# A change to a kernel

A Trainium2 kernel in raw Bass. Each change is traced through the code before it is run; then its result is given, and at the end why.

## The inputs

From the reference program:

~~~python
kernel_name = 'mk_macaron_d2_jaxref_r8_2c658b'
~~~

The reference program's inputs, by name, type and shape:

~~~text
L0_attn_x: float32 [8, 512, 128]
L0_attn_ln_gamma: float32 [128]
L0_attn_ln_beta: float32 [128]
L0_attn_in_proj_w: float32 [128, 512]
L0_attn_conv_w: float32 [256, 4]
L0_attn_conv_b: float32 [256]
L0_attn_x_proj_w: float32 [256, 40]
L0_attn_dt_proj_w: float32 [8, 256]
L0_attn_dt_proj_b: float32 [256]
L0_attn_A_log: float32 [256, 16]
L0_attn_D: float32 [256]
L0_attn_out_proj_w: float32 [256, 128]
L0_attn_glu_w: float32 [128, 256]
L0_attn_glu_b: float32 [256]
L0_ffn_W_gate: float32 [128, 8]
L0_ffn_W1: float32 [8, 128, 512]
L0_ffn_b1: float32 [8, 512]
L0_ffn_W2: float32 [8, 512, 128]
L0_ffn_b2: float32 [8, 128]
L1_attn_Wqkv: float32 [384, 128]
L1_attn_bqkv: float32 [384]
L1_attn_Wout: float32 [128, 128]
L1_attn_bout: float32 [128]
L1_ffn_w1s: float32 [128, 512]
L1_ffn_w2s: float32 [128, 512]
L1_ffn_w3s: float32 [512, 128]
L1_ffn_W1: float32 [8, 128, 512]
L1_ffn_W2: float32 [8, 128, 512]
L1_ffn_W3: float32 [8, 512, 128]
L1_ffn_Wg: float32 [128, 8]
~~~

## The kernel

This version passes the check below. Parts that the changes do not touch are left out, as marked.

~~~python
from contextlib import ExitStack
import numpy as np
import concourse.bass as bass
from concourse import mybir
F32 = mybir.dt.float32
F32R = mybir.dt.float32r
ALU = mybir.AluOpType
ACT = mybir.ActivationFunctionType
AX = mybir.AxisListType
NSEQ, SEQ, D = 8, 512, 128
P = 128
NT = SEQ // P
EPS = 1e-5
E = 8
HID = 512
# ... lines 16 to 20 left out
HG = 4
# ... lines 22 to 26 left out
        self.sem, self.base, self.unit = sem, base, unit
        self.place = {name: k + 1 for k, name in enumerate(steps)}
    def at(self, rnd, step=None):
        k = self.place[step] if step is not None else 1
        return self.base + self.unit * (rnd * len(self.place) + k)
# ... lines 32 to 68 left out
def transposes(eng, out, src, ident):
    for k in range(NT):
        x = eng.transpose(out[:, k * P:(k + 1) * P], src[:, k, :], ident[:])
    return x
def three(eng, out, ahi, alo, bhi, blo):
    eng.matmul(out, ahi, bhi, start=True, stop=False)
    eng.matmul(out, ahi, blo, start=False, stop=False)
    return eng.matmul(out, alo, bhi, start=False, stop=True)
def consts(nc, S, sb):
    C = dict(ident=sb("ident", [P, P]), eps=sb("eps", [P, 1]), one=sb("one", [P, 1]), pow2=sb("pow2", [P, E]))
    zeroed = S.count("ident_zeroed")
    def pool(eng):
        eng.memset(C["ident"][:], 0.0).then_inc(zeroed.sem)
        eng.wait_ge(zeroed.sem, zeroed.at(0))
        eng.affine_select(out=C["ident"][:], in_=C["ident"][:], compare_op=ALU.not_equal, fill=1.0,
                          base=0, pattern=[[-1, P]], channel_multiplier=1)
        eng.memset(C["one"][:], 1.0)
        eng.memset(C["eps"][:], EPS)
        for e in range(E):
            eng.memset(C["pow2"][:, e:e + 1], float(1 << (E - 1 - e)))
    with nc.Block() as block:
        block.gpsimd(pool)
    return C
# ... lines 92 to 94 left out
class Bank:
    def __init__(self, psum):
        self.psum, self.free = psum, None
    def wait(self, eng):
        if self.free is not None:
            eng.wait_ge(*self.free)
class Side:
    def __init__(self, eng, pieces, places, back=-1):
        self.eng, self.pieces, self.places, self.back, self.begun = eng, pieces, places, back, {}
# ... lines 104 to 118 left out
def ffn0_up(nc, S, sb, w, raw):
    W = dict(up_hi=sb("up_hi", [P, E, HID], F32R), up_lo=sb("up_lo", [P, E, HID], F32R), dn=sb("dn", [P, E, HC, D]), wg=sb("wg", [P, E]),
             b1=sb("b1", [P, E, HC]), b1_rows=sb("b1_rows", [E * HC, P]), b2=sb("b2", [E, D]))
    W["small"] = S.dma("f0_small_loaded", 1, ("wg", "b1", "b2"))
# ... lines 123 to 127 left out
    def sync_small(eng):
        eng.dma_start(W["wg"][:], w["gate"]).then_inc(W["small"].sem, 16)
# ... lines 130 to 145 left out
def ffn0(S, C, sb, W, tag, x_at, x_ready, acc, acc_ready, hbank, ybank, HB, YB, XB, late=0):
    NJ, NR, LEAD = E * HC, 3, 2
    END = NSEQ * NJ
    T = ln_tiles(sb, tag)
    xn, xT = sb("xn" + tag, [P, NT, D]), sb("xT" + tag, [P, SEQ])
    xT_hi = [sb(f"xT_hi{p}" + tag, [P, SEQ], F32R) for p in range(2)]
    xT_lo = [sb(f"xT_lo{p}" + tag, [P, SEQ], F32R) for p in range(2)]
    lg, top = sb("lg" + tag, [P, NT, E]), sb("top" + tag, [P, NT, 8])
# ... lines 154 to 158 left out
    pd = S.count(n + "_prep_dve", NSEQ, ("stats", "mv", "rs", "out", "lo", "lg", "top", "sel", "sub", "pick", "sum", "rec", "mk"))
    pa = S.count(n + "_prep_act", NSEQ, ("sd", "xT", "hi", "exp"))
    pp = S.count(n + "_prep_pe", NSEQ, ("T", "gate"))
# ... lines 162 to 166 left out
    def prep_pe(eng, s):
        q = s % 2
        eng.wait_ge(pd.sem, pd.at(s, "out"))
        XB.wait(eng)
        transposes(eng, XB.psum, xn, C["ident"]).then_inc(pp.sem)
        XB.free = (pd.sem, pd.at(s, "lo"))
        yield
        eng.wait_ge(pa.sem, pa.at(s, "xT"))
        if s == 0:
            eng.wait_ge(W["small"].sem, W["small"].at(0, "b2"))
        XB.wait(eng)
        for k in range(NT):
            x = eng.matmul(XB.psum[:, k * E:(k + 1) * E], xT[:, k * P:(k + 1) * P], W["wg"][:], start=True, stop=True)
        x.then_inc(pp.sem)
        XB.free = (pd.sem, pd.at(s, "lg"))
        yield
    def prep_act(eng, s):
        q = s % 2
        eng.wait_ge(pd.sem, pd.at(s, "mv"))
        root(eng, T, C["eps"]).then_inc(pa.sem)
        yield
        if s >= 1:
            eng.wait_ge(pp.sem, pp.at(s - 1, "gate"))
        eng.wait_ge(pp.sem, pp.at(s, "T"))
        eng.copy(xT[:], XB.psum[:]).then_inc(pa.sem)
# ... lines 192 to 194 left out
        eng.copy(xT_hi[q][:], XB.psum[:]).then_inc(pa.sem)
        yield
        eng.wait_ge(pd.sem, pd.at(s, "sub"))
        eng.activation(ex[:], lg[:], ACT.Exp).then_inc(pa.sem)
        yield
    def prep_dve(eng, s):
# ... lines 201 to 210 left out
        if s >= 1:
            eng.wait_ge(pp.sem, pp.at(s - 1, "T"))
        eng.wait_ge(pd.sem, pd.at(s, "rs"))
        normed(eng, T, xn, x_at(s)).then_inc(pd.sem)
        yield
        eng.wait_ge(pa.sem, pa.at(s, "hi"))
        eng.tensor_tensor(xT_lo[q][:], XB.psum[:], xT_hi[q][:].bitcast(F32), ALU.subtract).then_inc(pd.sem)
        yield
        eng.wait_ge(pp.sem, pp.at(s, "gate"))
        eng.tensor_copy(lg[:], XB.psum[:, 0:NT * E].rearrange("p (k e) -> p k e", e=E)).then_inc(pd.sem)
        yield
        eng.wait_ge(pd.sem, pd.at(s, "lg"))
        eng.memset(T["tick"][:], 0.0)
        for k in range(NT):
            x = eng.max(top[:, k, :], lg[:, k, :])
        x.then_inc(pd.sem)
        yield
        second, first = top[:, :, 1:2].to_broadcast([P, NT, E]), top[:, :, 0:1].to_broadcast([P, NT, E])
        eng.wait_ge(pd.sem, pd.at(s, "top"))
        eng.tensor_tensor(sel[:], lg[:], second, ALU.is_ge).then_inc(pd.sem)
        yield
        eng.wait_ge(pd.sem, pd.at(s, "sel"))
        eng.tensor_tensor(lg[:], lg[:], first, ALU.subtract).then_inc(pd.sem)
# ... lines 234 to 244 left out
        eng.scalar_tensor_tensor(mk[q][:], ex[:], 0.5 / E, den[:, :, None].to_broadcast([P, NT, E]), ALU.mult, ALU.mult).then_inc(pd.sem)
        yield
    def pe(eng):
        side = Side(eng, prep_pe, PREP_PE)
        for v in SLOTS:
            if 0 <= v < END:
                s, j = divmod(v, NJ)
                e, c = divmod(j, HC)
                H, h, q = HB[hbank(v)], slice(c * P, (c + 1) * P), s % 2
# ... lines 254 to 257 left out
                H.wait(eng)
                three(eng, H.psum[:], W["up_hi"][:, e, h], W["up_lo"][:, e, h], xT_hi[q][:], xT_lo[q][:]).then_inc(up_done.sem)
                H.free = (relu.sem, relu.at(v))
            if LEAD <= v < END + LEAD:
# ... lines 262 to 264 left out
                Y, r = YB[ybank(J // HC)], J % NR
                if s == 0 and c == 0:
                    eng.wait_ge(W["dn_ld"][e].sem, W["dn_ld"][e].at(0))
                if c == 0:
                    Y.wait(eng)
                eng.wait_ge(relu.sem, relu.at(J))
                for k in range(NT):
                    t = slice(k * P, (k + 1) * P)
                    x = eng.matmul(Y.psum[:, t], hf[r][:, t], W["dn"][:, e, c, :], start=c == 0 and k == 0, stop=c == HC - 1 and k == NT - 1, skip_group_check=True)
                x.then_inc(y_done.sem)
                if c == HC - 1:
                    Y.free = (acc_done.sem, acc_done.at(J // HC))
            s, j = divmod(v, NJ)
            if 0 <= s < NSEQ and j == 2:
                eng.wait_ge(pd.sem, pd.at(s, "mk"))
                XB.wait(eng)
                for k in range(NT):
                    x = eng.transpose(XB.psum[0:E, k * P:(k + 1) * P], mk[s % 2][:, k, :], C["ident"][:])
                x.then_inc(bias_p.sem)
                XB.free = (bias_a.sem, bias_a.at(s))
            if 0 <= s < NSEQ and j == 4:
                XB.wait(eng)
                for k in range(NT):
                    x = eng.matmul(XB.psum[:, k * P:(k + 1) * P], mkT[:, k * P:(k + 1) * P], W["b2"][:], start=True, stop=True)
                x.then_inc(bias_p.sem)
                XB.free = (bias_d.sem, bias_d.at(s))
            side.step(v)
            yield
    def act(eng):
        side = Side(eng, prep_act, PREP_ACT)
        for v in SLOTS:
            s, j = divmod(v, NJ)
            if 0 <= v < END:
# ... lines 298 to 303 left out
                eng.activation(hf[v % NR][:], HB[hbank(v)].psum[:], ACT.Relu, bias=W["b1"][:, e, c:c + 1]).then_inc(relu.sem)
                if j == 3:
# ... lines 306 to 308 left out
                    eng.copy(mkT[:], XB.psum[0:E, :]).then_inc(bias_a.sem)
            side.step(v)
            yield
    def dve(eng):
        side = Side(eng, prep_dve, PREP_DVE)
        for v in SLOTS:
            J = v - LEAD - late
            s, j = divmod(J, NJ)
            if 0 <= J < END:
                e, c = divmod(j, HC)
                q = s % 2
                if c == HC - 1:
# ... lines 321 to 328 left out
                    Y = YB[ybank(J // HC)].psum
# ... lines 330 to 332 left out
                if j == HC:
                    eng.wait_ge(bias_p.sem, bias_p.at(s, "mm"))
                    eng.wait_ge(acc_done.sem, acc_done.at(s * E))
                    eng.tensor_tensor(acc[q][:], acc[q][:], XB.psum[:].rearrange("p (k d) -> p k d", d=D), ALU.add).then_inc(bias_d.sem)
# ... lines 337 to 343 left out
def mamba(S, C, sb, a, x_at, x_ready, o, o_free, rows_dram, DH, XM):
# ... lines 345 to 349 left out
    T = ln_tiles(sb, "_m")
# ... lines 351 to 356 left out
    xn, xm, skip = sb("xn_m", [P, NT, D]), sb("xm_m", [P, NT, D]), two("skip", [P, NT, D])
# ... lines 358 to 369 left out
    zeroed = S.count("m_zeroed", 1, ("ones", "one_r", "xi", "b_hi", "b_lo"))
    rows_T, a_exp = S.count("m_rows_turned"), S.count("m_a_exp")
    ready = S.count("m_consts_ready", 1, ("cols", "a"))
    pd = S.count("m_prep_dve", NSEQ, ("stats", "mv", "rs", "out", "skip", "stats2", "mv2", "rs2", "out2", "h", "c00", "c10", "c01", "c11", "c02", "c12", "c03", "c13",
                                      "sp0", "du0", "sp1", "du1"))
    pa = S.count("m_prep_act", NSEQ, ("sd", "sd2", "e0", "e1", "e2", "e3", "u0", "u1", "x", "v0", "a0", "x0", "v1", "a1", "x1", "l0", "l1"))
    pp = S.count("m_prep_pe", NSEQ, ("T", "in0", "in1", "in2", "in3", "x", "dt0", "dt1"))
# ... lines 377 to 403 left out
    def spread(eng, tile, s, k, ld):
        eng.dma_start(tile[:], rows_dram[s % 2][k:k + 1, :].to_broadcast([P, SEQ])).then_inc(ld.sem, 16)
# ... lines 406 to 438 left out
    def prep_pe(eng, s):
        q = s % 2
        eng.wait_ge(pd.sem, pd.at(s, "out2"))
        XM.wait(eng)
        transposes(eng, XM.psum, xm, C["ident"]).then_inc(pp.sem)
        XM.free = (pd.sem, pd.at(s, "h"))
        yield
        for c in range(4):
            if c == 0 and s == 0:
                eng.wait_ge(mat_ld.sem, mat_ld.at(7))
            XM.wait(eng)
            eng.matmul(XM.psum[:], w_in[:, c * P:(c + 1) * P], hT[:], start=True, stop=True).then_inc(pp.sem)
            XM.free = (pa.sem, pa.at(s, f"e{c}"))
            yield
        eng.wait_ge(pa.sem, pa.at(s, "u1"))
        XM.wait(eng)
        for h in range(NH):
            x = eng.matmul(XM.psum[0:XW, :], w_x[:, h, :], u[q][:, h, :], start=h == 0, stop=h == NH - 1)
        x.then_inc(pp.sem)
        XM.free = (pa.sem, pa.at(s, "x"))
        yield
        for h in range(NH):
            XM.wait(eng)
            eng.matmul(XM.psum[:], w_dt2[:, h * P:(h + 1) * P], xdb[0:RANK, :], start=True, stop=True).then_inc(pp.sem)
            XM.free = (pa.sem, pa.at(s, f"v{h}"))
            yield
    def prep_act(eng, s):
        q = s % 2
        eng.wait_ge(pd.sem, pd.at(s, "mv"))
        root(eng, T, C["eps"]).then_inc(pa.sem)
        yield
        eng.wait_ge(pd.sem, pd.at(s, "mv2"))
        root(eng, T, C["eps"]).then_inc(pa.sem)
        yield
        for c in range(4):
# ... lines 474 to 480 left out
            eng.wait_ge(pp.sem, pp.at(s, f"in{c}"))
# ... lines 482 to 494 left out
        eng.wait_ge(pp.sem, pp.at(s, "x"))
        eng.copy(xdb[:], XM.psum[0:XW, :]).then_inc(pa.sem)
        yield
        for h in range(NH):
            if s >= 2 and h == 0:
                eng.wait_ge(db_done.sem, db_done.at((s - 1) * NJ - 1))
            eng.wait_ge(pp.sem, pp.at(s, f"dt{h}"))
# ... lines 502 to 509 left out
        for h in range(NH):
            eng.wait_ge(pa.sem, pa.at(s, f"x{h}"))
            eng.activation(du[q][:, h, :], du[q][:, h, :], ACT.Ln, bias=C["one"][:, 0:1]).then_inc(pa.sem)
            yield
    def prep_dve(eng, s):
# ... lines 515 to 525 left out
        normed(eng, T, xn, x_at(s)).then_inc(pd.sem)
        yield
        eng.wait_ge(pd.sem, pd.at(s, "out"))
        eng.tensor_tensor(skip[q][:], x_at(s)[:], xn[:], ALU.add).then_inc(pd.sem)
        yield
        bn_stats(eng, T, xn).then_inc(pd.sem)
# ... lines 532 to 538 left out
        if s >= 1:
            eng.wait_ge(pp.sem, pp.at(s - 1, "T"))
        eng.wait_ge(pd.sem, pd.at(s, "rs2"))
        normed(eng, T, xm, xn).then_inc(pd.sem)
        yield
        if s >= 1:
            eng.wait_ge(pp.sem, pp.at(s - 1, "in3"))
        eng.wait_ge(pp.sem, pp.at(s, "T"))
# ... lines 547 to 565 left out
    def tail_pe(eng, s):
        eng.wait_ge(td.sem, td.at(s, "y21"))
        XM.wait(eng)
# ... lines 569 to 571 left out
        XM.free = (ta.sem, ta.at(s, "gT"))
        yield
        for i in range(2):
            XM.wait(eng)
# ... lines 576 to 583 left out
            XM.free = (td.sem, td.at(s, f"go{i}"))
# ... lines 585 to 660 left out
    def pe(eng):
        side, late = Side(eng, prep_pe, PREP_PE), Side(eng, tail_pe, TAIL_PE, 1)
        for v in SLOTS:
            if v == -NJ:
                eng.wait_ge(vec_ld.sem, vec_ld.at(4))
                eng.transpose(XM.psum[:, 0:8], rows[0:8, :], C["ident"][0:8, 0:8]).then_inc(rows_T.sem)
                XM.free = (ready.sem, ready.at(0, "cols"))
# ... lines 668 to 701 left out
def front(nc, S, C, bank, xin, xout, a, f0):
    NJ, LM, LB = E * HC, 56, 110
    END = NSEQ * NJ
    with ExitStack() as ctx:
        def sb(name, shape, dt=F32):
            return ctx.enter_context(nc.sbuf_tensor(name, shape, dt))
        B = [Bank(b) for b in bank]
        HB, YB, DH, XB, XM = B[0:2], B[2:4], bank[4:6], B[6], B[7]
# ... lines 710 to 720 left out
        A = ffn0(S, C, sb, W, "a", lambda s: xp, lambda s: (x_ld.sem, x_ld.at(s)), acc, lambda s: (acc_ld.sem, acc_ld.at(s)),
                 lambda J: first(J, J + 1), lambda G: first(G, 4 * G + 6), HB, YB, XB)
        M = mamba(S, C, sb, a, lambda s: acc[s % 2], A["done"], o, lambda s: (out_st.sem, out_st.at(s - 2)), rows_dram, DH, XM)
        F = ffn0(S, C, sb, W, "b", lambda s: o[s % 2], M["done"], o, M["done"],
                 lambda J: second(J, LB + J), lambda G: second(G, LB + 4 * G), HB, YB, XB)
# ... lines 726 to 755 left out
        def dve(eng):
            eng.wait_ge(W["b1_T"].sem, W["b1_T"].at(0))
            eng.tensor_copy(W["b1"][:].rearrange("p e c -> p (e c)"), XB.psum[:, 0:E * HC]).then_inc(W["b1_at"].sem)
            weave((-12, A["dve"](eng)), (LM - NJ, M["dve"](eng)), (LB - 12, F["dve"](eng)))
        def pe(eng):
            eng.wait_ge(W["small"].sem, W["small"].at(0, "b2"))
            eng.transpose(XB.psum[:, 0:E * HC], W["b1_rows"][:], C["ident"][0:E * HC, 0:E * HC]).then_inc(W["b1_T"].sem)
            XB.free = (W["b1_at"].sem, W["b1_at"].at(0))
# ... lines 764 to 770 left out
def attention(nc, S, C, bank, xin, xout, a):
    NB, KP = SEQ // QB, SEQ + 2 * PAD
# ... lines 773 to 775 left out
    NU = NSEQ * GU
# ... lines 777 to 779 left out
    with ExitStack() as ctx:
        def sb(name, shape, dt=F32):
            return ctx.enter_context(nc.sbuf_tensor(name + "_a", shape, dt))
        def two(name, shape):
            return [sb(name + str(p), shape) for p in range(2)]
        T = ln_tiles(sb)
# ... lines 786 to 791 left out
        xp, xn = sb("xp", [P, NT, D]), sb("xn", [P, NT, D])
        xT = sb("xT", [P, KP])
# ... lines 794 to 802 left out
        BS, BT, BO, BZ, BX = bank[0:2], bank[2:4], bank[4], bank[5], bank[6:8]
        zeroed = S.count("a_zeroed", 1, ("w_q", "w_k", "b_rows", "ones"))
        small, mats = S.dma("a_biases_loaded", 2), S.dma("a_weights_loaded", 6)
        tri = S.count("a_masks", 1, ("band", "own", "fold") + tuple(f"{n}{r}" for n in ("ge", "le", "own", "fold") for r in range(HG)))
# ... lines 807 to 810 left out
        pp = S.count("a_prep_pe", NSEQ, ("T", "m0", "m1", "m2", "m3", "vm0", "vm1", "vm2", "vm3", "m4", "m5", "m6", "m7"))
        pa = S.count("a_prep_act", NSEQ, ("xT", "e0", "e2", "e4", "e6"))
        pd = S.count("a_prep_dve", NSEQ, ("e1", "e3", "v0", "v1", "v2", "v3", "e5", "e7"))
# ... lines 814 to 852 left out
        def pool(eng):
# ... lines 854 to 857 left out
            eng.memset(band[:], 0.0).then_inc(tri.sem)
            eng.memset(own[:], 0.0).then_inc(tri.sem)
            eng.memset(fold[:], 0.0).then_inc(tri.sem)
            quarter = [slice(32 * r, 32 * r + 32) for r in range(HG)]
            for r, p in enumerate(quarter):
                eng.wait_ge(tri.sem, tri.at(0, f"ge{r - 1}" if r else "fold"))
                eng.affine_select(out=band[p, :], in_=band[p, :], compare_op=ALU.is_ge, fill=-1e30, base=0, pattern=[[1, KW]], channel_multiplier=-1).then_inc(tri.sem)
            for r, p in enumerate(quarter):
                eng.wait_ge(tri.sem, tri.at(0, f"le{r - 1}" if r else "ge3"))
                eng.affine_select(out=band[p, :], in_=band[p, :], compare_op=ALU.is_ge, fill=-1e30, base=WIN - 1, pattern=[[-1, KW]], channel_multiplier=1).then_inc(tri.sem)
            for r, p in enumerate(quarter):
                eng.wait_ge(tri.sem, tri.at(0, f"own{r - 1}" if r else "le3"))
                eng.memset(own[p, HD * r:HD * r + HD], 1.0).then_inc(tri.sem)
            for r, p in enumerate(quarter):
                eng.wait_ge(tri.sem, tri.at(0, f"fold{r - 1}" if r else "own3"))
                eng.affine_select(out=fold[p, :], in_=fold[p, :], compare_op=ALU.not_equal, fill=1.0, base=0, pattern=[[-1, QB]], channel_multiplier=1).then_inc(tri.sem)
            eng.wait_ge(tri.sem, tri.at(0, "fold3"))
            eng.memset(xT[:, 0:PAD], 0.0)
            eng.memset(xT[:, PAD + SEQ:], 0.0).then_inc(padded.sem)
# ... lines 877 to 883 left out
            for s in range(NSEQ):
                eng.wait_ge(ox_ld.sem, ox_ld.at(s))
                eng.wait_ge(bias_d.sem, bias_d.at(0, "all"))
                eng.tensor_tensor(o[s % 2][:], o[s % 2][:], b_all[:, 1:2, :].to_broadcast([P, NT, D]), ALU.add).then_inc(ob_done.sem)
        BANK = {n: BX[k % 2] for k, n in enumerate(("T", "m0", "m1", "op", "m2", "m3", "vm0", "vm1", "vm2", "vm3", "m4", "m5", "m6", "m7"))}
        PLACES = ((("T",), (), ()), (("m0",), ("m1",), ()), (("op",), ("m2",), ("m3",)), (("vm0",), ("vm1",), ()), (("vm2",), ("vm3",), ()), (("m4",), ("m5",), ()), (("m6",), ("m7",), ()), ((), (), ()))
        def prep_pe(eng, s, name):
            q, X = s % 2, BANK[name]
            if name == "T":
# ... lines 893 to 897 left out
                transposes(eng, X, xn, C["ident"]).then_inc(pp.sem)
            elif name[0] == "m":
                k = int(name[1])
                g, wx = k // 2, (w_q, w_k)[k % 2]
                if k == 0:
# ... lines 903 to 906 left out
                    eng.wait_ge(pa.sem, pa.at(s, "xT"))
                elif k == 1:
                    eng.wait_ge(pa.sem, pa.at(s, "xT"))
# ... lines 910 to 924 left out
                eng.matmul(X[:], wx[:, g, :], xT[:, PAD:PAD + SEQ], start=True, stop=True).then_inc(pp.sem)
            else:
# ... lines 927 to 935 left out
                for j in range(BB):
                    b = BB * k + j
                    x = eng.matmul(X[0:KW, j * D:(j + 1) * D], xT[:, b * QB:b * QB + KW], w_v[:], start=True, stop=True)
                x.then_inc(pp.sem)
        def prep_act(eng, s, name):
            q, X = s % 2, BANK[name]
            if name == "T":
                eng.wait_ge(pp.sem, pp.at(s, "T"))
                if s >= 1:
                    eng.wait_ge(pp.sem, pp.at(s - 1, "m7"))
                eng.copy(xT[:, PAD:PAD + SEQ], X[:]).then_inc(pa.sem)
            elif name in ("m0", "m2", "m4", "m6"):
# ... lines 948 to 955 left out
                eng.wait_ge(pp.sem, pp.at(s, name))
# ... lines 957 to 960 left out
        def prep_dve(eng, s, name):
            q, X = s % 2, BANK[name]
            if name in ("m1", "m3", "m5", "m7"):
# ... lines 964 to 968 left out
                eng.wait_ge(pp.sem, pp.at(s, name))
                eng.tensor_scalar(kT[q][g][:, PAD:PAD + SEQ], X[:], b_cols[:, HG + g:HG + g + 1], None, ALU.add).then_inc(pd.sem)
            elif name[0] == "v":
# ... lines 972 to 974 left out
                eng.wait_ge(pp.sem, pp.at(s, name))
                x = eng.tensor_tensor(vb4[q][:, BB * k:BB * k + BB, :, 0:VW - 1], X[0:KW, :].rearrange("p (b g c) -> p b g c", b=BB, g=HG),
                                      b_all[0:KW, 0:1, :].rearrange("p a (g c) -> p a g c", g=HG).to_broadcast([KW, BB, HG, VW - 1]), ALU.add)
# ... lines 978 to 1006 left out
        def norm_dve(eng, s):
# ... lines 1008 to 1013 left out
            if s >= 1:
                eng.wait_ge(pp.sem, pp.at(s - 1, "T"))
            eng.wait_ge(ln_d.sem, ln_d.at(s, "rs"))
            normed(eng, T, xn, xp).then_inc(ln_d.sem)
        def norm_act(eng, s):
            eng.wait_ge(ln_d.sem, ln_d.at(s, "mv"))
            root(eng, T, C["eps"]).then_inc(ln_a.sem)
# ... lines 1021 to 1034 left out
        def mask(eng, u, c):
            if u == 0 and c == 0:
                eng.wait_ge(tri.sem, tri.at(0, "fold3"))
# ... lines 1038 to 1040 left out
            eng.scalar_tensor_tensor(sc[u % 4][:, c * BB:(c + 1) * BB, :], BS[c][:, 0:BB * KW].rearrange("p (b k) -> p b k", k=KW), scale,
                                     band[:, None, :].to_broadcast([P, BB, KW]), ALU.mult, ALU.add).then_inc(sm_done.sem)
        def less_max(eng, u):
# ... lines 1044 to 1047 left out
            eng.tensor_tensor(X[:], X[:], M[:, :, None].to_broadcast([P, UB, KW]), ALU.subtract).then_inc(sub_done.sem)
# ... lines 1049 to 1051 left out
        def turn(eng, u, c):
# ... lines 1053 to 1056 left out
            for j in range(BB):
                x = eng.transpose(BT[c][0:KW, j * P:(j + 1) * P], sc[u % 4][:, c * BB + j, :], C["ident"][:])
# ... lines 1059 to 1076 left out
        def normalize(eng, u):
# ... lines 1078 to 1084 left out
            eng.tensor_tensor(Z[:], O[:, :, 0:VW - 1], R[:, :, None].to_broadcast([P, UB, HG * HD]), ALU.mult).then_inc(on_done.sem)
            eng.wait_ge(on_done.sem, on_done.at(u, "on"))
            eng.tensor_tensor(Z[:], Z[:], own[:, None, :].to_broadcast([P, UB, HG * HD]), ALU.mult).then_inc(on_done.sem)
# ... lines 1088 to 1098 left out
        def pe(eng):
            eng.wait_ge(small.sem, small.at(1))
            eng.transpose(BX[0][:, 0:2 * HG], b_rows[:], C["ident"][0:2 * HG, 0:2 * HG]).then_inc(bias_p.sem)
# ... lines 1102 to 1104 left out
            for name in BANK:
                if name != "op":
                    prep_pe(eng, 0, name)
# ... lines 1108 to 1110 left out
            for t in range(NU + 2):
# ... lines 1112 to 1115 left out
                for place in range(3):
# ... lines 1117 to 1122 left out
                    for name in PLACES[k][place]:
                        if name == "op" and 1 <= s < NSEQ:
                            project_pe(eng, s - 1)
                        if name != "op" and s + 1 < NSEQ:
                            prep_pe(eng, s + 1, name)
# ... lines 1128 to 1195 left out
NU = 2
# ... lines 1197 to 1202 left out
def ffn1_kept(nc, S, sb, w):
    K = dict(up_hi=[sb(f"k_up_hi{u}", [P, E + 1, HID], F32R) for u in range(NU)],
             up_lo=[sb(f"k_up_lo{u}", [P, E + 1, HID], F32R) for u in range(NU)],
             wg=sb("k_wg", [P, E]), tri=sb("k_tri", [P, P], F32R), one_r=sb("k_one_r", [P, P], F32R), one_f=sb("k_one_f", [P, P]),
             steps128=sb("k_steps128", [P, TILES]), tile_no=sb("k_tile_no", [P, RT]), cap=sb("k_cap", [P, E]), ids=sb("k_ids", [P, TILES]),
             part=sb("k_part", [P, 2]), spare=sb("k_spare", [P, 2, P]), last=sb("k_last", [P, 1]))
    tri_f = sb("k_tri_f", [P, P])
    K["made"] = S.count("k_tables", 1, ("spare", "tri_f", "mask", "tri", "one_f", "one", "cap", "ids", "s128", "no", "part", "last"))
    made = K["made"]
    def numbers(eng, out, step, base, across):
        eng.iota(out, [[step, out.shape[1]]], base=base, channel_multiplier=across, allow_small_or_imprecise_dtypes=True).then_inc(made.sem)
    def pool(eng):
        eng.iota(K["spare"][:], [[P * P, 2], [1, P]], base=TOK, channel_multiplier=P, allow_small_or_imprecise_dtypes=True).then_inc(made.sem)
        eng.memset(tri_f[:], 1.0).then_inc(made.sem)
        eng.wait_ge(made.sem, made.at(0, "tri_f"))
        eng.affine_select(out=tri_f[:], in_=tri_f[:], compare_op=ALU.is_gt, fill=0.0, base=0, pattern=[[1, P]], channel_multiplier=-1).then_inc(made.sem)
        eng.wait_ge(made.sem, made.at(0, "mask"))
        eng.tensor_copy(K["tri"][:], tri_f[:]).then_inc(made.sem)
        eng.memset(K["one_f"][:], 1.0).then_inc(made.sem)
        eng.wait_ge(made.sem, made.at(0, "one_f"))
        eng.tensor_copy(K["one_r"][:], K["one_f"][:]).then_inc(made.sem)
        numbers(eng, K["cap"][:], TOK, 0, 0)
        numbers(eng, K["ids"][:], P, 0, 1)
        numbers(eng, K["steps128"][:], P, 0, 0)
        numbers(eng, K["tile_no"][:], 1, 0, 0)
        numbers(eng, K["part"][:], P, 0, 1)
        numbers(eng, K["last"][:], 1, TOK, 1)
    K["pool"] = pool
    return K
def ffn1(nc, S, C, bank, xin, xout, w, K, M, tag, first):
# ... lines 1233 to 1235 left out
    with ExitStack() as ctx:
        def sb(name, shape, dt=F32):
            return ctx.enter_context(nc.sbuf_tensor(name + tag, shape, dt))
# ... lines 1239 to 1244 left out
        xn, xT = ring(2, "xn", [P, NT, D]), ring(2, "xT", [P, SEQ])
        xT_hi, xT_lo = sb("xT_hi", [P, TOK], F32R), sb("xT_lo", [P, TOK], F32R)
        lg, ge, wt, oh = (sb(n, [P, NT, E]) for n in ("lg", "ge", "wt", "oh"))
        mx, v1, slot_f = (sb(n, [P, NT]) for n in ("mx", "v1", "slot_f"))
        ohr, run = sb("ohr", [P, NT, E], F32R), ring(2, "run", [P, E])
        slot = sb("slot", [P, TILES], U32)
        cnt, ntl, tcum, gap = (sb(n, [P, E]) for n in ("cnt", "ntl", "tcum", "gap"))
        many, te_c, te_g = sb("many", [P, E, TILES]), sb("te_c", [P, RT, E - 1]), sb("te_g", [P, RT, E - 1])
        te_f, te, js, sel = sb("te_f", [P, RT]), sb("te", [P, RT], I32), sb("js", [P, RT]), sb("sel", [P, 2, RT])
        rows, into, near, source = sb("rows", [P, 2, P]), sb("into", [P, RT], U32), sb("near", [P, RT]), sb("source", [P, RT], U32)
        gel, hf, hT = ring(2, "gel", [P, HID]), ring(4, "hf", [P, HID]), ring(2, "hT", [P, HID])
        xg, yb = ring(R, "xg", [P, D]), ring(R, "yb", [P, D])
        x_hi, x_lo = ring(R, "x_hi", [P, P], F32R), ring(R, "x_lo", [P, P], F32R)
        yl = ring(4, "yl", [P, NT, D])
        up_hi, up_lo = K["up_hi"], K["up_lo"]
        B = [Bank(b) for b in bank]
        HB, HT, XB, YB, RANKS = B[0:4], B[4:6], B[6], B[7], Bank(bank[7][:, 2 * P:2 * P + (NT + 1) * E])
        GROUPS = ((0,), (1, 2, 3), (4, 5, 6, 7))
        wg_ld, spare_st = S.dma("f1_gate_loaded"), S.dma("f1_lists_cleared")
        x_ld = [S.dma(f"f1_x{g}_loaded", len(G)) for g, G in enumerate(GROUPS)]
        dn_ld = [S.dma("f1_shared_down_loaded"), S.dma("f1_down_loaded", E)]
        ln_d, ln_a = S.count("f1_norm_dve", len(GROUPS), ("stats", "mv", "rs", "nm")), S.count("f1_norm_act", len(GROUPS))
        pa = S.count("f1_prep_act", NSEQ, ("xn", "xT", "hi"))
        x_T, x_lod = S.count("f1_prep_turned", NSEQ), S.count("f1_prep_lo", NSEQ)
        pp = S.count("f1_prep_pe", NSEQ, ("gate", "rank"))
        pd = S.count("f1_prep_dve", NSEQ, ("lg", "max", "ge", "wt", "v1", "st", "o0", "oh", "ohr", "row", "own", "sum", "run", "slot"))
        xn_st = [S.dma(f"f1_xn{q}_stored", NSEQ // 2) for q in range(2)]
        listed = S.dma("f1_ids_listed", TILES)
        rt = S.count("f1_route", 1, ("cnt", "many", "ntl", "tcum", "gap", "te_c", "te_f", "te", "te_g", "js", "number", "least", "s0", "s1", "into", "near", "source"))
        rows_ld, chosen = S.dma("f1_lists_loaded"), S.count("f1_rows_chosen")
        sup, sgel, shf = S.count("f1_shared_up", AJ), S.count("f1_shared_gelu", AJ), S.count("f1_shared_hidden", AJ)
        sdn, sacc = S.count("f1_shared_down", AJ), S.count("f1_shared_acc", NSEQ)
# ... lines 1277 to 1284 left out
        if first:
# ... lines 1286 to 1288 left out
            K["split"] = S.count("f1_weights_split", (E + 1) * NU, ("hi", "lo"))
            zeroed, zero_st = S.count("f1_zeroed"), S.dma("f1_spare_rows_zeroed")
        split = K["split"]
# ... lines 1292 to 1300 left out
        def sync(eng):
# ... lines 1302 to 1304 left out
            eng.dma_start(K["wg"][:], w["gate"]).then_inc(wg_ld.sem, 16)
# ... lines 1306 to 1310 left out
            if first:
                eng.wait_ge(zeroed.sem, zeroed.at(0))
                eng.dma_start(xn_tok[TOK:TOK + P, :], zero[:]).then_inc(zero_st.sem, 16)
                eng.wait_ge(K["made"].sem, K["made"].at(0, "spare"))
            eng.dma_start(lists[:, :].rearrange("(c j l) o -> j c (l o)", l=P, j=P), K["spare"][:]).then_inc(spare_st.sem, 16)
            for s in range(NSEQ):
                if first:
                    sync_weights(eng, s + 1)
                eng.wait_ge(pa.sem, pa.at(s, "xn"))
                eng.dma_start(tokens(xn_tok, s), xn[s % 2][:]).then_inc(xn_st[s % 2].sem, 16)
# ... lines 1321 to 1349 left out
        def pool(eng):
            if first:
                eng.memset(zero[:], 0.0).then_inc(zeroed.sem)
                K["pool"](eng)
                split_weights(eng, 0)
            eng.wait_ge(spare_st.sem, spare_st.at(0))
            for s in range(NSEQ):
# ... lines 1357 to 1359 left out
                for t in range(s * NT, s * NT + NT):
                    eng.indirect_dma_start(lists[:, :], bass.IndirectOffsetOnAxis(slot[:, t:t + 1], 0), K["ids"][:, t:t + 1], None).then_inc(listed.sem, 16)
            if first:
                eng.wait_ge(zero_st.sem, zero_st.at(0))
            for q in range(2):
                eng.wait_ge(xn_st[q].sem, xn_st[q].at(NSEQ // 2 - 1))
            eng.wait_ge(rt.sem, rt.at(0, "source"))
            for h in range(-R, RT + 2):
                if h + R < RT:
                    if h >= 0:
                        eng.wait_ge(t_T.sem, t_T.at(h))
                    eng.indirect_dma_start(xg[h % R][:], None, xn_tok[:, :], bass.IndirectOffsetOnAxis(source[:, h + R:h + R + 1], 0)).then_inc(xg_ld[h % R].sem, 16)
                if 0 <= h - 2 < RT:
                    eng.wait_ge(t_yc.sem, t_yc.at(h - 2))
                    eng.indirect_dma_start(yr[:, :], bass.IndirectOffsetOnAxis(into[:, h - 2:h - 1], 0), yb[(h - 2) % R][:], None).then_inc(yb_st[(h - 2) % R].sem, 16)
            for i, s in enumerate(FINAL):
                if s < NE:
# ... lines 1377 to 1383 stand in the diff
            def step(v):
                for s in range(NSEQ):
                    for _ in range(places.count(v - 2 * s)):
                        if s not in live:
                            live[s] = pieces(eng, s)
                        next(live[s], None)
            return step
        def prep_pe(eng, s):
            q = s % 2
            eng.wait_ge(pa.sem, pa.at(s, "xn"))
            XB.wait(eng)
            transposes(eng, XB.psum, xn[q], C["ident"]).then_inc(x_T.sem)
            XB.free = (x_lod.sem, x_lod.at(s))
            yield
            if s == 0:
                eng.wait_ge(wg_ld.sem, wg_ld.at(0))
            eng.wait_ge(pa.sem, pa.at(s, "xT"))
            YB.wait(eng)
            for k in range(NT):
                x = eng.matmul(YB.psum[:, k * E:(k + 1) * E], xT[q][:, k * P:(k + 1) * P], K["wg"][:], start=True, stop=True)
            x.then_inc(pp.sem)
            YB.free = (pd.sem, pd.at(s, "lg"))
            yield
            if s == 0:
                eng.wait_ge(K["made"].sem, K["made"].at(0, "last"))
            eng.wait_ge(pd.sem, pd.at(s, "ohr"))
            RANKS.wait(eng)
            x = eng.matmul(RANKS.psum[:, 0:NT * E], K["tri"][:], ohr[:].rearrange("p k e -> p (k e)"), start=True, stop=False, skip_group_check=True)
            for k in range(NT):
                n = NT - k
                x = eng.matmul(RANKS.psum[:, (k + 1) * E:(NT + 1) * E], K["one_r"][:], ohr[:, k:k + 1, :].to_broadcast([P, n, E]), start=False, stop=k == NT - 1, skip_group_check=True)
            x.then_inc(pp.sem)
            RANKS.free = (pd.sem, pd.at(s, "run"))
            yield
        def prep_act(eng, s):
            q = s % 2
            g = group_of(s)
            eng.wait_ge(ln_d.sem, ln_d.at(g, "nm"))
            if s >= 2:
                eng.wait_ge(x_T.sem, x_T.at(s - 2))
                eng.wait_ge(xn_st[q].sem, xn_st[q].at(s // 2 - 1))
            for k in range(NT):
                t = s * NT + k
                x = eng.activation(xn[q][:, k, :], x_all[:, t, :], ACT.Identity, bias=nm[:, t:t + 1], scale=rs[:, t:t + 1])
            x.then_inc(pa.sem)
            yield
            if s >= 2:
                eng.wait_ge(pp.sem, pp.at(s - 2, "gate"))
            eng.wait_ge(x_T.sem, x_T.at(s))
            eng.copy(xT[q][:], XB.psum[:]).then_inc(pa.sem)
            yield
            eng.copy(xT_hi[:, s * SEQ:(s + 1) * SEQ], XB.psum[:]).then_inc(pa.sem)
            yield
        def prep_dve(eng, s):
            cols = slice(s * SEQ, (s + 1) * SEQ)
            pow2 = C["pow2"][:, None, :].to_broadcast([P, NT, E])
            def wide(t):
                return t[:, :, None].to_broadcast([P, NT, E])
            eng.wait_ge(pa.sem, pa.at(s, "hi"))
            eng.tensor_tensor(xT_lo[:, cols], XB.psum[:], xT_hi[:, cols].bitcast(F32), ALU.subtract).then_inc(x_lod.sem)
            yield
            if s >= 1:
# ... lines 1446 to 1458 stand in the diff
            eng.tensor_tensor(wt[:], wide(v1), pow2, ALU.is_ge).then_inc(pd.sem)
            eng.wait_ge(pd.sem, pd.at(s, "st"))
            eng.tensor_copy(oh[:, :, 0:1], wt[:, :, 0:1]).then_inc(pd.sem)
            eng.tensor_tensor(oh[:, :, 1:E], wt[:, :, 1:E], wt[:, :, 0:E - 1], ALU.subtract).then_inc(pd.sem)
            eng.wait_ge(pd.sem, pd.at(s, "oh"))
            eng.tensor_copy(ohr[:], oh[:]).then_inc(pd.sem)
            yield
            eng.wait_ge(pp.sem, pp.at(s, "rank"))
            old, new = (run[s % 2], run[(s + 1) % 2]) if s else (K["cap"], run[1])
            R8 = RANKS.psum.rearrange("p (k e) -> p k e", e=E)
            eng.tensor_tensor(wt[:], R8[:, 0:NT, :], old[:, None, :].to_broadcast([P, NT, E]), ALU.add).then_inc(pd.sem)
            eng.wait_ge(pd.sem, pd.at(s, "row"))
            eng.tensor_tensor(wt[:], wt[:], oh[:], ALU.mult).then_inc(pd.sem)
            eng.wait_ge(pd.sem, pd.at(s, "own"))
            eng.reduce_sum(slot_f[:], wt[:], AX.X).then_inc(pd.sem)
            eng.tensor_tensor(new[:], R8[:, NT, :], old[:], ALU.add).then_inc(pd.sem)
            eng.wait_ge(pd.sem, pd.at(s, "run"))
            eng.tensor_copy(slot[:, tokens_at(s)], slot_f[:]).then_inc(pd.sem)
            yield
        def norms_dve(eng, g):
            G = GROUPS[g]
            t = slice(G[0] * NT, G[-1] * NT + NT)
            eng.wait_ge(x_ld[g].sem, x_ld[g].at(len(G) - 1))
            for s in G:
                for k in range(s * NT, s * NT + NT):
                    x = eng.bn_stats(stats[:, k, :], x_all[:, k, :])
# ... lines 1485 to 1494 left out
        def norms_act(eng, g):
# ... lines 1496 to 1498 left out
            eng.activation(sd[:, t], mv[:, t, 1], ACT.Sqrt, bias=C["eps"][:, 0:1]).then_inc(ln_a.sem)
        def shared_up(eng, J):
# ... lines 1501 to 1506 left out
            for u in range(NU):
                HB[2 * r + u].wait(eng)
                x = three(eng, HB[2 * r + u].psum[:], up_hi[u][:, E, h], up_lo[u][:, E, h], xT_hi[:, at], xT_lo[:, at])
                HB[2 * r + u].free = (shf.sem, shf.at(J))
            x.then_inc(sup.sem)
        def shared_down(eng, J):
            s, c = divmod(J, HC)
            Y = HT[s % 2]
            if J == 0:
                eng.wait_ge(dn_ld[0].sem, dn_ld[0].at(0))
            if c == 0:
                Y.wait(eng)
            eng.wait_ge(shf.sem, shf.at(J))
            for k in range(NT):
                t = slice(k * P, (k + 1) * P)
                x = eng.matmul(Y.psum[:, t], hf[J % 4][:, t], dn[:, E, c, :], start=c == 0 and k == 0, stop=c == HC - 1 and k == NT - 1, skip_group_check=True)
            x.then_inc(sdn.sem)
            Y.free = (sacc.sem, sacc.at(s))
        def shared_act(eng, J):
# ... lines 1526 to 1531 left out
            eng.activation(gel[r][:], HB[2 * r].psum[:], ACT.Gelu).then_inc(sgel.sem)
        def shared_dve(eng, J):
# ... lines 1534 to 1539 left out
            eng.tensor_tensor(hf[J % 4][:], gel[r][:], HB[2 * r + 1].psum[:], ALU.mult).then_inc(shf.sem)
        def shared_sum(eng, J):
            s, c = divmod(J, HC)
            if c == HC - 1:
                X = x_all[:, tokens_at(s), :]
                if s >= NE:
                    eng.wait_ge(added.sem, added.at(FINAL.index(s)))
                eng.wait_ge(sdn.sem, sdn.at(J))
                eng.scalar_tensor_tensor(X, HT[s % 2].psum[:].rearrange("p (k d) -> p k d", d=D), 0.5, X, ALU.mult, ALU.add).then_inc(sacc.sem)
        def turn_in(eng, h):
            eng.wait_ge(xg_ld[h % R].sem, xg_ld[h % R].at(h // R))
            XB.wait(eng)
            eng.transpose(XB.psum[:, 0:P], xg[h % R][:], C["ident"][:]).then_inc(t_T.sem)
            XB.free = (t_lo.sem, t_lo.at(h))
        def choose(eng):
            eng.wait_ge(rows_ld.sem, rows_ld.at(0))
            eng.wait_ge(rt.sem, rt.at(0, "s1"))
            YB.wait(eng)
            RANKS.wait(eng)
            for c in range(2):
                x = eng.matmul(YB.psum[:, 0:RT], rows[:, c, :], sel[:, c, :], start=c == 0, stop=c == 1)
            x.then_inc(chosen.sem)
            YB.free = (rt.sem, rt.at(0, "near"))
        def pe(eng):
            prep = prep_steps(eng, prep_pe, R_PE)
            for v in SLOTS:
                if 0 <= v < EJ:
                    shared_up(eng, v)
                if 0 <= v - 2 < EJ:
                    shared_down(eng, v - 2)
                prep(v)
                if v == CHOOSE:
                    choose(eng)
            expert = {}
            turn_in(eng, 0)
            turn_in(eng, 1)
            eng.wait_ge(dn_ld[1].sem, dn_ld[1].at(E - 1))
            if first:
                eng.wait_ge(split.sem, split.at((E + 1) * NU - 1, "lo"))
            for h in range(RT + 2):
                if h < RT:
                    if h % U == 0:
                        _, r = nc.values_load_multi_w_load_instructions(te[0:1, h:h + U], engines=(mybir.EngineType.PE,), min_val=0, max_val=E - 1)
                        expert.update(zip(range(h, h + U), r))
                    e, r = expert[h], h % 2
                    eng.wait_ge(t_lo.sem, t_lo.at(h))
                    for u in range(NU):
                        hi, lo = (t[u][:, bass.ds(e, 1), :].rearrange("p a n -> p (a n)") for t in (up_hi, up_lo))
                        HB[2 * r + u].wait(eng)
                        x = three(eng, HB[2 * r + u].psum[:], x_hi[h % R][:], x_lo[h % R][:], hi, lo)
                        HB[2 * r + u].free = (t_hf.sem, t_hf.at(h))
# ... lines 1591 to 1593 left out
                if 1 <= h <= RT:
                    r = (h - 1) % 2
                    eng.wait_ge(t_hf.sem, t_hf.at(h - 1))
                    HT[r].wait(eng)
                    for c in range(HC):
                        x = eng.transpose(HT[r].psum[:, c * P:(c + 1) * P], hf[r][:, c * P:(c + 1) * P], C["ident"][:])
                    x.then_inc(t_ht.sem)
                    HT[r].free = (t_hc.sem, t_hc.at(h - 1))
                if h >= 2:
                    r, e = h % 2, expert[h - 2]
                    YB.wait(eng)
                    eng.wait_ge(t_hc.sem, t_hc.at(h - 2))
                    for c in range(HC):
                        x = eng.matmul(YB.psum[:, 0:D], hT[r][:, c * P:(c + 1) * P], dn[:, bass.ds(e, 1), c, :].rearrange("p a n -> p (a n)"), start=c == 0, stop=c == HC - 1)
                    x.then_inc(t_dn.sem)
                    YB.free = (t_yc.sem, t_yc.at(h - 2))
# ... lines 1610 to 1614 left out
        def hi_in(eng, h):
# ... lines 1616 to 1618 left out
            eng.copy(x_hi[h % R][:], XB.psum[:, 0:P]).then_inc(t_hi.sem)
        def act(eng):
            prep = prep_steps(eng, prep_act, R_ACT)
            for v in SLOTS:
# ... lines 1623 to 1626 left out
                prep(v)
            hi_in(eng, 0)
            hi_in(eng, 1)
            for h in range(RT + 1):
                if h < RT:
# ... lines 1632 to 1637 left out
                    eng.activation(gel[r][:], HB[2 * r].psum[:], ACT.Gelu).then_inc(t_gel.sem)
                if h + 2 < RT:
                    hi_in(eng, h + 2)
                if h >= 1:
# ... lines 1642 to 1645 left out
                    eng.copy(hT[r][:], HT[r].psum[:]).then_inc(t_hc.sem)
            for J in range(EJ, AJ):
                shared_act(eng, J)
        def lo_in(eng, h):
# ... lines 1650 to 1652 left out
            eng.tensor_tensor(x_lo[h % R][:], XB.psum[:, 0:P], x_hi[h % R][:].bitcast(F32), ALU.subtract).then_inc(t_lo.sem)
        def tables_dve(eng):
            def by_tile(ap):
                return ap[:, :, None].to_broadcast([P, RT, E - 1])
            def by_expert(ap):
                return ap[:, None, 0:E - 1].to_broadcast([P, RT, E - 1])
            eng.wait_ge(pd.sem, pd.at(NSEQ - 1, "slot"))
            eng.tensor_tensor(cnt[:], run[NSEQ % 2][:], K["cap"][:], ALU.subtract).then_inc(rt.sem)
            eng.wait_ge(rt.sem, rt.at(0, "cnt"))
            eng.tensor_tensor(many[:], cnt[:, :, None].to_broadcast([P, E, TILES]), K["steps128"][:, None, :].to_broadcast([P, E, TILES]), ALU.is_gt).then_inc(rt.sem)
# ... lines 1663 to 1665 left out
            eng.tensor_tensor_scan(tcum[:], K["one_f"][:, 0:E], ntl[:], 0.0, ALU.mult, ALU.add).then_inc(rt.sem)
            eng.tensor_scalar(gap[:], ntl[:], -1.0, float(TILES), ALU.mult, ALU.add).then_inc(rt.sem)
            eng.wait_ge(rt.sem, rt.at(0, "gap"))
            eng.tensor_tensor(te_c[:], by_tile(K["tile_no"]), by_expert(tcum), ALU.is_ge).then_inc(rt.sem)
# ... lines 1670 to 1677 left out
            eng.tensor_tensor(js[:], js[:], K["tile_no"][:], ALU.add).then_inc(rt.sem)
# ... lines 1679 to 1681 left out
            for c in range(2):
                eng.tensor_scalar(sel[:, c, :], js[:], K["part"][:, c:c + 1], None, ALU.is_equal).then_inc(rt.sem)
        def rows_dve(eng):
            eng.wait_ge(chosen.sem, chosen.at(0))
            eng.tensor_copy(into[:], YB.psum[:, 0:RT]).then_inc(rt.sem)
            eng.tensor_scalar(near[:], YB.psum[:, 0:RT], K["last"][:, 0:1], None, ALU.min).then_inc(rt.sem)
            eng.wait_ge(rt.sem, rt.at(0, "near"))
            eng.tensor_copy(source[:], near[:]).then_inc(rt.sem)
        def dve(eng):
            prep = prep_steps(eng, prep_dve, R_DVE)
            for v in SLOTS:
                if v in (-6, -4, -3):
                    norms_dve(eng, (-6, -4, -3).index(v))
                if 0 <= v < EJ:
                    shared_dve(eng, v)
# ... lines 1697 to 1703 stand in the diff
            lo_in(eng, 0)
            lo_in(eng, 1)
            for h in range(RT + 2):
                if h < RT:
                    r = h % 2
                    if h >= 2:
                        eng.wait_ge(t_ht.sem, t_ht.at(h - 2))
                    else:
                        eng.wait_ge(sdn.sem, sdn.at(EJ - 1))
                    eng.wait_ge(t_gel.sem, t_gel.at(h))
                    eng.tensor_tensor(hf[r][:], gel[r][:], HB[2 * r + 1].psum[:], ALU.mult).then_inc(t_hf.sem)
                if h + 2 < RT:
                    lo_in(eng, h + 2)
                if h >= 2:
# ... lines 1718 to 1721 left out
                    eng.tensor_scalar(yb[r][:], YB.psum[:, 0:D], 0.5, None, ALU.mult).then_inc(t_yc.sem)
# ... lines 1723 to 1739 left out
def program(nc, a, out):
    with ExitStack() as ctx:
        S = Signals(nc, ctx)
        C = consts(nc, S, lambda name, shape, dt=F32: ctx.enter_context(nc.sbuf_tensor(name, shape, dt)))
        bank = [ctx.enter_context(nc.psum_tensor(f"bank{b}", [P, SEQ], F32)) for b in range(8)]
# ... lines 1745 to 1750 left out
        front(nc, S, C, bank, x[0], x[1], a, f0)
        K = ffn1_kept(nc, S, lambda name, shape, dt=F32: ctx.enter_context(nc.sbuf_tensor(name, shape, dt)), f1)
        ffn1(nc, S, C, bank, x[1], x[2], f1, K, M, "_f1", True)
        attention(nc, S, C, bank, x[2], x5, a)
        ffn1(nc, S, C, bank, x5[SEQ:, :], out, f1, K, M, "_f1b", False)
# ... lines 1756 to 1773 left out
~~~

## The check

Each version is built for the chip and then run in the instruction-level simulator with its race detector on. The run must end, and the outputs must be finite and agree with the reference within bounds. A version can fail by a data race, a semaphore race, a deadlock, NaN or inf, wrong values, a read of memory that it has not written, or a refusal by the build. The simulator fills memory that was never written with NaN and refuses most reads of bytes that still belong to an earlier tile.

## Change 1, to the kernel above

~~~diff
--- before.py
+++ after.py
@@ -1377,7 +1377,7 @@
                     eng.wait_ge(sacc.sem, sacc.at(s))
                 eng.wait_ge(yl_ld[i % 4].sem, yl_ld[i % 4].at(i // 4))
                 eng.tensor_tensor(x_all[:, tokens_at(s), :], x_all[:, tokens_at(s), :], yl[i % 4][:], ALU.add).then_inc(added.sem)
-        R_ACT, R_PE, R_DVE = (-6, -4, -4), (-5, -3, -1), (-3, -2, -2, 0)
+        R_ACT, R_PE, R_DVE = (-6, -4, -4), (-5, -3, 0), (-2, -2, -1, 1)
         SLOTS, CHOOSE = range(-6, EJ + 2), EJ - 4
         def prep_steps(eng, pieces, places):
             live = {}
@@ -1446,13 +1446,13 @@
                 eng.wait_ge(pd.sem, pd.at(s - 1, "slot"))
             eng.wait_ge(pp.sem, pp.at(s, "gate"))
             eng.tensor_copy(lg[:], YB.psum[:, 0:NT * E].rearrange("p (k e) -> p k e", e=E)).then_inc(pd.sem)
-            yield
             eng.wait_ge(pd.sem, pd.at(s, "lg"))
             eng.reduce_max(mx[:], lg[:], AX.X).then_inc(pd.sem)
             eng.wait_ge(pd.sem, pd.at(s, "max"))
             eng.tensor_tensor(ge[:], lg[:], wide(mx), ALU.is_ge).then_inc(pd.sem)
             eng.wait_ge(pd.sem, pd.at(s, "ge"))
             eng.tensor_tensor(wt[:], ge[:], pow2, ALU.mult).then_inc(pd.sem)
+            yield
             eng.wait_ge(pd.sem, pd.at(s, "wt"))
             eng.reduce_sum(v1[:], wt[:], AX.X).then_inc(pd.sem)
             eng.wait_ge(pd.sem, pd.at(s, "v1"))
@@ -1697,7 +1697,7 @@
                 if 0 <= v - 2 < EJ:
                     shared_sum(eng, v - 2)
                 prep(v)
-                if v == 2 * NSEQ - 1:
+                if v == 2 * NSEQ:
                     tables_dve(eng)
                 if v == CHOOSE + 1:
                     rows_dve(eng)
~~~

### Trace

1. The diff, hunk by hunk.
- Hunk 1: `R_PE` goes from (-5,-3,-1) to (-5,-3,0), and `R_DVE` from (-3,-2,-2,0) to (-2,-2,-1,1). `R_ACT` stays (-6,-4,-4). These place the prep pieces touching banks XB, YB, RANKS and semaphores `pd`, `pp`, `x_lod`.
- Hunk 2: in `prep_dve`, the `yield` after the `lg` copy moves below the `wt` multiply. Buffers are lg, mx, ge, wt; the order of increments inside one round is unchanged.
- Hunk 3: `tables_dve` is called at v == 16 instead of 15.

2. Piece table. `step(v)` runs `next` once for each match of `v - 2 * s`, with s ascending.
- PE: T at 2s-5, gate at 2s-3, rank at 2s.
- ACT: xn at 2s-6, xT and hi at 2s-4.
- DVE piece 1 (`xT_lo`, increments x_lod) is at 2s-2. Piece 2 (wait for slot of s-1, wait for gate, lg, max, ge, wt) is at 2s-2. Piece 3 (v1, st, o0, oh, ohr) is at 2s-1. Piece 4 (wait for rank, row, own, sum, run, slot) is at 2s+1.

3. Hunk 1 on the DVE queue: does piece 2 of round s still come after piece 4 of round s-1? Piece 2 opens with `if s >= 1:` and `eng.wait_ge(pd.sem, pd.at(s - 1, "slot"))`. Its slot is v = 2s-2. Piece 4 of s-1 sits at v = 2(s-1)+1 = 2s-1, one slot later.
- v=-2: s=0 runs pieces 1 and 2, giving lg, max, ge, wt.
- v=-1: s=0 runs piece 3, giving v1, st, o0, oh, ohr. The pd count is now 9.
- v=0: s=0 has 0 in no place, so nothing runs. s=1 has -2 twice: piece 1, then piece 2, which waits for `pd.at(0, "slot")`. The tuple has 14 names and slot is the last, so the wait needs 14.
- v=1: s=0 would run piece 4, bringing 10 to 14. It lies behind the wait in the same queue.
VectorE's queue is strict FIFO by the Trainium skill's tensor engine page, and only DVE instructions increment `pd`. The count stays at 9, so the wait never passes. In the old places piece 4 of s=0 and piece 2 of s=1 were both at v=0, with s=0 first, so the wait was met.

4. Does PE stop even before that? At v=-1 PE runs T of s=2: `XB.wait(eng)` needs `x_lod.at(1)`. DVE increments it in piece 1 of s=1, now at v=0, after `shared_dve(eng, 0)`. That multiply reads `gel[0]` and HB[1], filled after PE's `shared_up(0)` at v=0, which is behind T of s=2. The waits of `shared_dve` are in lines left out. If they cover its inputs, as the data needs, this is a second cycle: PE at v=-1 waits for DVE at v=0, and DVE waits for PE at v=0. In the old places piece 1 of s=1 was at v=-1, with no shared multiply in front of it. This cycle rests partly on unseen lines; step 3 does not.

5. PE rank moved to 2s. It waits for `pd.at(s, "ohr")`, from DVE at 2s-1. At s=0 PE v=0 would wait for DVE v=-1, which is reachable by itself. By slot number the rank at v=2s precedes piece 4 at 2s+1.

6. Hunk 2, moved `yield`: max, ge, wt each still follow their own `pd` wait, and every increment keeps its place in the tuple order. Within one round nothing is lost. Across rounds, piece 2 of s+1 ahead of piece 4 of s would overwrite wt and put increments out of round order, but the slot wait blocks before that, so neither a data race nor a semaphore race is reached.

7. Hunk 3: last round s=7 has piece 4 at v=15, before `tables_dve` at v=16 by queue order, and `tables_dve` waits for `pd.at(NSEQ - 1, "slot")`. The call placement is sound and would never be reached. `rows_dve` stays at CHOOSE + 1, later if EJ is large; the value of EJ is left out.

8. Weighing. `front` is untouched, so the first failure lies in the first `ffn1`. The DVE self-wait at v=0 is certain on every schedule: 14 is required, 9 are available, and the remaining five increments sit behind the wait. The probable PE/DVE cycle on XB ends the same way. No wrong value, NaN or race comes out before the queues stop. The forecast is a deadlock.

Verdict before the run: it deadlocks (chance of passing: 2 in 100).

### Result

The version deadlocked.

~~~text
DeadlockException: Deadlock detected!
simulate(): machine quiescent with 16 timeline(s) still parked — deadlock:
  Core 0: ACT waits for PE, PE waits for DVE, DVE waits for ACT.
  Core 0: ACT is stuck at I-14880 (Activation, kernel.py:1532): f1_shared_up (Sem185) is 0 and must be >= 1. PE I-16236 (Matmult, kernel.py:76) would add 1, but comes 10 instructions after I-16225, where PE is stuck; 63 more instructions would add to it.
  Core 0: PE is stuck at I-16225 (Matmult, kernel.py:71): f1_prep_lo (Sem176) is 1 and must be >= 2. DVE I-15496 (TensorTensor, kernel.py:1443) would add 1, but comes 1 instruction after I-15494, where DVE is stuck; 14 more instructions would add to it.
  Core 0: DVE is
~~~

## Trying a fix

Step 4 found this: PE, at I-16225, needs `f1_prep_lo` 2 but has 1, while ACT holds `f1_shared_up` 0; the DVE entry is cut. Piece 1 needs -3 back. Step 3's hidden slot cycle needs piece 2 at -1, behind the preceding round's piece 4.

~~~diff
--- before.py
+++ after.py
@@ -1378,5 +1378,5 @@
                 eng.wait_ge(yl_ld[i % 4].sem, yl_ld[i % 4].at(i // 4))
                 eng.tensor_tensor(x_all[:, tokens_at(s), :], x_all[:, tokens_at(s), :], yl[i % 4][:], ALU.add).then_inc(added.sem)
-        R_ACT, R_PE, R_DVE = (-6, -4, -4), (-5, -3, 0), (-2, -2, -1, 1)
+        R_ACT, R_PE, R_DVE = (-6, -4, -4), (-5, -3, 0), (-3, -1, -1, 1)
         SLOTS, CHOOSE = range(-6, EJ + 2), EJ - 4
         def prep_steps(eng, pieces, places):
~~~

At v=-1 the first two rounds' DVE work precedes `shared_dve(eng, 0)`, so PE's gate and T can finish. At v=2s-1, piece 4 of s-1 precedes pieces 2 and 3 of s, meeting the slot wait. Rank at 2s follows `ohr` at 2s-1. The gate now precedes the preceding round's rank in bank 7, but their columns differ and the gate's result is complete. Left-out waits and EJ remain the main risk; passing is likely. Chance of passing: 88 in 100.

The patched version passed the check.

The pass confirms that places (-3, -1, -1, 1) clear both stalls together; neither number was tested alone, and the patched version was not run on a chip. It cures the fault, giving up the later `xT_lo` place and the separate slots of pieces 2 and 3. "the first two rounds' DVE work" is too wide: piece 4 of s=0 comes at v=1, as do pieces 2 and 3 of s=1, and piece 4 of s=1 comes at v=3. The forecast names its reliance on left-out waits and EJ.

## Why change 1 failed

A bank's release must not stand behind work that itself needs PE instructions queued behind one that is parked on that bank. This follows from the code's queue order. Before the change, place -3 put the release ahead of the first shared multiply. The Trainium skill's tensor engine page makes ScalarE and VectorE strict FIFO and keeps matmuls in program order, so a chip would hang too (not run).

The trace in hindsight. The forecast was right, but the trace ranked the wrong fault first. Step 4 found the reported block and relied on left-out waits of `shared_dve`; the message bears it out and adds ACT as the middle link. Its DVE entry is cut; that DVE stands at the first shared multiply follows from "DVE waits for ACT" and from the s=1 subtract coming one instruction later.

Step 8 is false in "The DVE self-wait at v=0 is certain on every schedule": DVE parked in front of the s=1 subtract, so the slot wait behind it was not reached. Step 3's walk of v=0 leaves out `shared_dve(eng, 0)`, which `dve` queues before `prep(v)`. Whether the slot wait is reached therefore depends on the left-out waits of `shared_dve`; that it could never pass does not.

The arithmetic of step 3 holds: 9 increments against 14 needed. By the code it is a second fault that would block once the first were gone; no run showed it alone. The patched version removes it by order: at v=2s-1 piece 4 of s-1 runs before piece 2 of s, since `step` takes s in ascending order.

To carry over. When software-pipeline places are shifted on one engine, list for each slot what precedes the moved piece on its own queue, and follow every wait that the moved piece makes or releases, bank-free waits among them, across all engines at every slot, above all where the main loop starts. Then find which blocked wait each queue meets first.
